# A change to a kernel

A Trainium2 kernel in raw Bass. Each change is traced through the code before it is run; then its result is given, and at the end why.

## The inputs

The reference program's inputs, by name, type and shape:

~~~text
x: float32 [3125, 256]
src: int32 [50000]
dst: int32 [50000]
edge_attr_128: float32 [50000, 128]
edge_attr_16: float32 [50000, 16]
edge_attr_64: float32 [50000, 64]
edge_weight1: float32 [50000, 1]
L0_gnn_W_in2f: float32 [256, 256]
L0_gnn_Wf1: float32 [64, 256]
L0_gnn_bf1: float32 [256]
L0_gnn_Wf2: float32 [256, 256]
L0_gnn_bf2: float32 [256]
L0_gnn_Wo1: float32 [256, 256]
L0_gnn_bo1: float32 [256]
L0_gnn_Wo2: float32 [256, 256]
L0_gnn_bo2: float32 [256]
L0_ffn_router_w: float32 [8, 256]
L0_ffn_w1: float32 [8, 256, 256]
L0_ffn_b1: float32 [8, 256]
L0_ffn_w2: float32 [8, 256, 256]
L0_ffn_b2: float32 [8, 256]
L1_gnn_W_l: float32 [256, 256]
L1_gnn_b_l: float32 [256]
L1_gnn_W_r: float32 [256, 256]
L1_gnn_b_r: float32 [256]
L1_gnn_W_e: float32 [16, 256]
L1_gnn_att: float32 [4, 64]
L1_gnn_W_res: float32 [256, 256]
L1_gnn_bias: float32 [256]
L1_ffn_Wg: float32 [256, 8]
L1_ffn_bg: float32 [8]
L1_ffn_W1: float32 [8, 256, 1024]
L1_ffn_b1: float32 [8, 1024]
L1_ffn_W2: float32 [8, 1024, 256]
L1_ffn_b2: float32 [8, 256]
L2_gnn_W1: float32 [256, 128]
L2_gnn_b1: float32 [128]
L2_gnn_W2: float32 [128, 64]
L2_gnn_b2: float32 [64]
L2_gnn_W3: float32 [64, 128]
L2_gnn_b3: float32 [128]
L2_gnn_W4: float32 [128, 256]
L2_gnn_b4: float32 [256]
L2_ffn_Wr: float32 [256, 8]
L2_ffn_br: float32 [8]
L2_ffn_W1: float32 [8, 256, 256]
L2_ffn_b1: float32 [8, 256]
L2_ffn_g1: float32 [8, 256]
L2_ffn_be1: float32 [8, 256]
L2_ffn_m1: float32 [8, 256]
L2_ffn_v1: float32 [8, 256]
L2_ffn_W2: float32 [8, 256, 256]
L2_ffn_b2: float32 [8, 256]
L2_ffn_g2: float32 [8, 256]
L2_ffn_be2: float32 [8, 256]
L2_ffn_m2: float32 [8, 256]
L2_ffn_v2: float32 [8, 256]
L2_ffn_Wo: float32 [8, 256, 256]
L2_ffn_bo: float32 [8, 256]
L3_gnn_Wn: float32 [256, 256]
L3_gnn_bn: float32 [256]
L3_gnn_We: float32 [256, 128]
L3_gnn_be: float32 [256]
L3_gnn_attn: float32 [1, 1, 256]
L3_ffn_gate_w: float32 [256, 8]
L3_ffn_gate_b: float32 [8]
L3_ffn_w1: float32 [8, 256, 1024]
L3_ffn_b1: float32 [8, 1024]
L3_ffn_w2: float32 [8, 1024, 256]
L3_ffn_b2: float32 [8, 256]
~~~

## The kernel

This version passes the check below. Parts that the changes do not touch are left out, as marked.

~~~python
from contextlib import ExitStack
import numpy as np
import concourse.bass as bass
from concourse import mybir
F32 = mybir.dt.float32
I32 = mybir.dt.int32
BF16 = mybir.dt.bfloat16
FP16 = mybir.dt.float16
U16 = mybir.dt.uint16
ALU = mybir.AluOpType
ACT = mybir.ActivationFunctionType
AX = mybir.AxisListType
P = 128
N = 3125
D = 256
DC = D // P
E = 50000
NT = -(-N // P)
NP = NT * P
TAIL = N - (NT - 1) * P
EC = E // P
EX = E - EC * P
PAIR = 2 * P
BATCH = 4
TWO = BATCH // 2
RING = 5
NB = -(-(E // PAIR + NT) // (TWO * RING)) * RING
# ... lines 28 to 35 left out
META = 4
SPAN = 512
# ... lines 38 to 40 left out
ITEMS = PAIRS + NT * (SPANS - 1)
UN = 5
NI = NT // UN
assert NT % UN == 0
def at(tensor, t, width):
    if isinstance(t, int):
        return tensor[:, t * width:(t + 1) * width]
    return tensor[:, bass.ds(t * width, width)]
class Placement:
    def __init__(self, nc, s, key, other, fields, weighted):
        self.key, self.other, self.fields, self.weighted = key, other, fields, weighted
        self.first = {}
        at_column = 0
        for name, width in fields:
# ... lines 55 to 57 left out
        self.width = at_column + META
        self.pos = self.meta = None
# ... lines 60 to 80 left out
    def sb(self, name, shape, dt=F32):
        return self.ctx.enter_context(self.nc.sbuf_tensor(f"{self.name}_{name}", shape, dt))
# ... lines 83 to 87 left out
class Net:
    def __init__(self, nc, arrays, ctx):
# ... lines 90 to 94 left out
        self.before = s.sb("before", [P, P])
# ... lines 96 to 98 left out
        self.columns = s.sb("columns", [P, P])
# ... lines 100 to 106 left out
        self.by_dst = Placement(nc, s, "dst", "src", (("edge_attr_128", 128), ("edge_attr_16", 16)), False)
# ... lines 108 to 111 left out
        self.counts = nc.dram_tensor("counts", [(ITEMS + P) * P, SPAN], U16, kind="Internal").ap()
# ... lines 113 to 116 left out
    def table(self, width):
        if width not in self.tables:
            self.tables[width] = self.nc.dram_tensor(f"table{width}", [NP, width], F32, kind="Internal").ap()
# ... lines 120 to 128 left out
def tiled(ap, width):
    return ap.rearrange("p (t d) -> p t d", d=width)
# ... lines 131 to 140 left out
        self.xn = s.sb("xn", [P, UN * D])
        self.xT = s.sb("xT", [P, UN * D])
# ... lines 143 to 148 left out
        self.normed = s.sem("normed")
# ... lines 150 to 184 left out
    def turn(self, pe, net, q, k, width=D, tick=None):
# ... lines 186 to 193 left out
    def keep(self, act, q, k, rows=P, chunks=DC):
# ... lines 195 to 199 left out
    def project(self, pe, q, k, out, weights, last=True):
# ... lines 201 to 204 left out
def setup(net):
# ... lines 206 to 244 left out
class Numbering:
    def __init__(self, s, shared, to, near, far, weight):
        self.to, self.near, self.far, self.weight = to, near, far, weight
# ... lines 248 to 273 left out
    def vector(self, dve, net):
        to, near, far = self.to, self.near, self.far
# ... lines 276 to 298 left out
        link(dve.tensor_copy(t["ahead"], t["ps"][:, 0, 0:NT]))
        link(dve.tensor_copy(t["count"], t["ps"][:, 1, 0:NT]))
        base, pairs, first = t["base"], t["pairs"], t["first"]
# ... lines 302 to 307 left out
        link(dve.scalar_tensor_tensor(base, first, float(PAIR), t["ahead"], ALU.mult, ALU.add))
        link(dve.tensor_scalar(base, base, -1.0, None, ALU.add))
        pos = (t["pos_a"], t["pos_b"])
# ... lines 311 to 345 left out
class CellNumbering:
    COLUMNS = 13
    GROUPS = EC // COLUMNS
# ... lines 349 to 352 left out
        self.to, self.near, self.far, self.weight, self.t = to, near, far, weight, shared
        assert self.COLUMNS * self.GROUPS == EC and self.OF_PART * self.COLUMNS == self.ROWS <= P and self.OF_PART % 2 == 0
        wide, cells, blocks = [P, EC + 1], [P, CELLS], [P, NT]
        self.key = s.sb("cell_key", wide)
# ... lines 357 to 361 left out
        self.before = s.sb("cell_before", [P, P], BF16)
# ... lines 363 to 385 left out
        self.first = s.sb("cell_first", blocks)
# ... lines 387 to 398 left out
        self.taken = s.sem("cell_taken")
# ... lines 400 to 417 left out
    def vector(self, dve, net):
        t, to, near, far = self.t, self.to, self.near, self.far
        key, a_i, b_i = self.key, t["part"], self.part_b
# ... lines 421 to 518 left out
    def tensor(self, pe, net):
        pe.sem_inc(self.hot_free, 2)
        pe.sem_inc(self.taken, 2)
# ... lines 522 to 550 left out
        for j in range(EC):
            g, c = divmod(j, self.COLUMNS)
            i, row = divmod(j, self.ROWS)
            if c == 0:
                pe.wait_ge(self.hot_ready, g + self.GROUPS + 2)
            out = self.ps[:, (g % 2 * self.COLUMNS + c) % 2, 0:CELLS]
            own = self.ident[0:self.ROWS, row:row + 1].to_broadcast([self.ROWS, P])
            pe.wait_ge(self.taken, j + 1)
            pe.matmul(out, self.before[:, :], self.hot[g % 2][:, c * KEYS:c * KEYS + CELLS], start=True, stop=False)
            pe.matmul(out, own, at(self.upto_high, i, CELLS), start=False, stop=False)
# ... lines 561 to 572 stand in the diff
        self.tick = s.sem(f"scatter_tick_{to.key}")
# ... lines 574 to 590 stand in the diff
        if self.placed is not None:
# ... lines 592 to 607 stand in the diff
                c = self.to.first[name]
                if j < EC:
                    rows = tiled(self.a[name][0:EC * P, :].rearrange("(p j) w -> p (j w)", p=P)[:, j * w:(j + w_j) * w], w)
                else:
                    rows = self.a[name][EC * P:E, :].unsqueeze(1)
                sp.dma_start(rec[:, :, c:c + w], rows).then_inc(self.left_loaded, 16)
    def scatter_left(self, pool):
        to = self.to
        pool.wait_ge(self.left_loaded, 16 * len(to.fields) * len(self.left))
        if self.placed is not None:
            pool.wait_ge(self.placed, self.chunks + 1)
        pool.sem_inc(self.tick, 1)
        for n, (j, w_j, p) in enumerate(self.left):
            pool.tensor_copy(tiled(self.rec[n][0:p, 0:w_j * to.width], to.width)[:, :, to.number:to.width],
                             to.meta[0:p, j * META:(j + w_j) * META].rearrange("p (j r) -> p j r", r=META))\
                .then_inc(self.left_copied, 1)
        pool.wait_ge(self.left_copied, len(self.left))
        for n, (j, w_j, p) in enumerate(self.left):
            for c in range(w_j):
# ... lines 627 to 633 stand in the diff
            to.pos = s.sb(f"pos_{to.key}", [P, EC + 1], I32)
            to.meta = s.sb(f"meta_{to.key}", [P, (EC + 1) * META])
            to.blanked = s.sem(f"blanked_{to.key}")
# ... lines 637 to 642 stand in the diff
def l0_gnn_nodes(net):
    nc, a = net.nc, net.a
    table = net.table(D)
    JC = 13
    CHUNKS = EC // JC
    DEEP = 3
    assert CHUNKS % DEEP == 0
    with ExitStack() as ctx:
# ... lines 651 to 657 left out
        by_dst = Numbering(s, shared, net.by_dst, dst, src, None)
        scatter = Scatter(s, net, net.by_src, JC, DEEP, CHUNKS, placed=by_src.pos_ready)
# ... lines 660 to 672 left out
        def _(sp):
            for name, into in (("src", src), ("dst", dst), ("edge_weight1", weight)):
                flat = a[name] if name != "edge_weight1" else a[name].rearrange("e o -> (e o)")
                sp.dma_start(into[:, 0:EC], flat[0:EC * P].rearrange("(p j) -> p j", p=P)).then_inc(ids_loaded, 16)
                sp.dma_start(into[0:EX, EC:EC + 1], flat[EC * P:E].rearrange("(p j) -> p j", j=1)).then_inc(ids_loaded, 16)
            sp.dma_start(wv, chunked(a["L0_gnn_W_in2f"])).then_inc(w_loaded, 16)
            sp.wait_ge(blank_step, 4)
            for to in (net.by_src, net.by_dst):
                sp.dma_start(to.records.rearrange("(p n t) r -> p n (t r)", p=P, t=BLANKS),
                             blank[to.key][:, :].unsqueeze(1).to_broadcast([P, ST // BLANKS, BLANKS * to.width])).then_inc(to.blanked, 16)
# ... lines 683 to 689 left out
            sp.wait_ge(net.by_dst.blanked, 16)
# ... lines 691 to 755 left out
class Gather:
    def __init__(self, s, net, placed, table, width, lo):
        self.net, self.placed, self.table, self.width, self.lo, self.n = net, placed, table, width, lo, placed.width - lo
        self.rec = [s.sb(f"rec{b}", [P, BATCH * self.n]) for b in range(RING)]
        self.idx = [s.sb(f"idx{b}", [P, BATCH], I32) for b in range(RING)]
        self.rows = [s.sb(f"rows{b}", [P, BATCH * width]) for b in range(RING)]
# ... lines 762 to 768 left out
        self.pool_tick = s.sem("pool_tick")
# ... lines 770 to 774 left out
    def load(self, sp, more=None):
        with sp.Fori(0, NB // RING) as i:
            for b in range(RING):
                self.load_batch(sp, i * RING + b, b)
                if more is not None:
                    more(sp, i * RING + b, b)
    def gather_batch(self, pool, q, b):
        pool.wait_ge(self.hot_ready, q + 1)
        pool.wait_ge(self.rows_free, q + 1)
        pool.sem_inc(self.pool_tick, 1)
        for k in range(BATCH):
            pool.indirect_dma_start(at(self.rows[b], k, self.width), None, self.table,
                                    bass.IndirectOffsetOnAxis(self.idx[b][:, k:k + 1], 0)).then_inc(self.rows_loaded[b], 16)
# ... lines 788 to 796 left out
    def columns(self, b, k, c, w):
# ... lines 798 to 832 left out
def block_of(eng, placed, pair):
    return eng.value_load(placed.block_row[0:1, bass.ds(pair, 1)], min_val=0, max_val=NT - 1)
def open_sums(net, pe, ps, opens):
    width = ps.shape[1]
    for lo in range(0, width, 512):
# ... lines 838 to 844 stand in the diff
    WIDE = BATCH * P
# ... lines 846 to 852 stand in the diff
        bf1_low = s.sb("bf1_low", [P, HC])
        bf1_cols = s.sb("bf1_cols", [P, HC * P])
# ... lines 855 to 866 left out
        loaded = s.sem("loaded")
# ... lines 868 to 999 left out
        def _(act):
# ... lines 1001 to 1007 left out
            def power(q, i, b):
                for c in range(HC):
                    act.wait_ge(hidden, HC * q + c + 1)
                    act.wait_ge(hid_ready, HC * q + c + 1)
                    act.activation(raised[c][:, :], ps_h[:, c, :], ACT.Abs, bias=bf1[:, c:c + 1]).then_inc(sized, 1)
# ... lines 1013 to 1015 left out
                for c in range(HC):
                    act.wait_ge(powered, HC * q + c + 1)
                    act.activation(raised[c][:, :], raised[c][:, :], ACT.Ln, bias=half[:, :], scale=0.5).then_inc(logged, 1)
# ... lines 1019 to 1027 left out
THIRD = (0, 1, 2, 0, 1)
def third_free(q):
# ... lines 1030 to 1042 stand in the diff
        bo1_low = s.sb("bo1_low", [P, DC])
        bo1_cols = s.sb("bo1_cols", [P, DC * P])
# ... lines 1045 to 1050 left out
        loaded = s.sem("loaded")
# ... lines 1052 to 1062 left out
        def _(sp):
# ... lines 1064 to 1068 left out
            for q in range(CHUNKS):
                scatter.load(sp, q, q // DEEP, q % DEEP)
            scatter.load_left(sp)
        @block.gpsimd
        def _(pool):
# ... lines 1074 to 1080 stand in the diff
            dve.wait_ge(loaded, 80)
            link(dve.memset(half[:, :], 0.5))
# ... lines 1083 to 1130 left out
        def _(act):
# ... lines 1132 to 1134 left out
            def power(t, i, b):
# ... lines 1136 to 1143 left out
                act.activation(raised[b][:, :], raised[b][:, :], ACT.Ln, bias=half[:, :], scale=0.5).then_inc(logged, 1)
            skewed(act, (0, lambda t, i, b: f.keep(act, t, b)), (2, power), ring=UN, total=NT)
GROUP = UN * P
# ... lines 1147 to 1149 left out
def moe(net, name, router, bias, layers, last, last_bias):
    nc, a = net.nc, net.a
    with ExitStack() as ctx:
        s = net.scope(name, ctx)
        xT = s.sb("xT", [P, DC * NP])
        logits = s.sb("logits", [P, NT * EXPERTS])
        mix = s.sb("mix", [P, NT * EXPERTS])
        moe_front(net, name, logits, router, xT=xT)
# ... lines 1158 to 1164 stand in the diff
        s = net.scope(name + "f", ctx)
        f = Front(s)
        rows = s.sb("rows", [EXPERTS, D])
# ... lines 1168 to 1172 left out
        copied = s.sem("copied")
        kept = s.sem("kept")
        logits_ready = s.sem("logits_ready")
        pool_tick = s.sem("pool_tick")
# ... lines 1177 to 1191 stand in the diff
                    if xn is not None:
                        pool.wait_ge(f.normed, t + 1)
                        pool.sem_inc(pool_tick, 1)
                        pool.tensor_copy(at(xn, t, D), at(f.xn, k, D)).then_inc(copied, 1)
                        continue
                    pool.wait_ge(f.xT_ready, UN + t + 1)
                    pool.sem_inc(pool_tick, 1)
                    for c in range(DC):
                        ins = pool.tensor_copy(xT[:, bass.ds(c * NP + t * P, P)], f.lhsT(k, c))
                    ins.then_inc(copied, 1)
        @block.vector
        def _(dve):
# ... lines 1204 to 1213 left out
            def normalize(t, i, k):
                if xn is not None:
                    dve.wait_ge(copied, t + 1)
# ... lines 1217 to 1219 left out
            def keep(t, i, k):
                if keeps_tokens:
                    dve.wait_ge(f.normed, t + 1)
                    dve.tensor_tensor(at(net.x, t, D), at(net.x, t, D), at(f.xn, k, D), ALU.add).then_inc(kept, 1)
            def logit(t, i, k):
                dve.wait_ge(f.projected, UN + t + 1)
                dve.sem_inc(dve_tick, 1)
                dve.tensor_copy(at(logits, t, EXPERTS), ps[:, THIRD[k], 0:EXPERTS]).then_inc(logits_ready, 1)
# ... lines 1228 to 1243 left out
        def _(act):
            f.start_scalar(act)
            f.root(act, net)
            with act.Fori(0, NI) as i:
                for k in range(UN):
                    t = i * UN + k
                    if xT is not None:
                        act.wait_ge(copied, t + 1)
# ... lines 1252 to 1262 left out
def softmax_experts(dve, link, act_exp, vals, best, out, total):
    link(dve.tensor_reduce(best[:, :], by_expert(vals), AX.X, ALU.max))
    link(dve.tensor_tensor(by_expert(out), by_expert(vals), over_experts(best), ALU.subtract))
    act_exp()
# ... lines 1267 to 1273 stand in the diff
            s = net.scope(name + "c", ctx)
            lg = s.sb("lg", [P, NT * EXPERTS])
# ... lines 1276 to 1287 left out
            loaded = s.sem("loaded")
# ... lines 1289 to 1294 left out
            if to:
                ahead = s.sb("ahead", [P, NT * EXPERTS])
                either = s.sb("either", [P, NT * EXPERTS])
                start = s.sb("start", [P, EXPERTS])
                groups = s.sb("groups", [P, EXPERTS])
                groups_i = s.sb("groups_i", [P, EXPERTS], I32)
                slot = s.sb("slot", [P, NT])
                room = s.sb("room", [P, NT])
                group_no_i = s.sb("group_no_i", [P, to.groups], I32)
# ... lines 1304 to 1314 stand in the diff
                act.wait_ge(to_power, 1)
                act.activation(power[:, :], power[:, :], ACT.Exp).then_inc(powered, 1)
# ... lines 1317 to 1322 left out
                        .then_inc(counted, 1)
            @block.gpsimd
# ... lines 1325 to 1330 stand in the diff
                def act_exp():
                    dve.sem_inc(to_power, 1)
                    dve.wait_ge(powered, 1)
                if bias is None:
                    link(dve.tensor_copy(lg[:, :], logits[:, :]))
# ... lines 1336 to 1426 left out
def moe_bias(net, name, mix, bias, acc):
    nc = net.nc
    with ExitStack() as ctx:
        s = net.scope(name + "b", ctx)
        rows = s.sb("rows", [EXPERTS, D])
# ... lines 1432 to 1435 left out
        loaded = s.sem("loaded")
        taken = s.sem("taken")
# ... lines 1438 to 1481 left out
def moe_experts(net, name, xT, mix, acc, layers, last):
# ... lines 1483 to 1488 left out
    with ExitStack() as ctx:
# ... lines 1490 to 1517 left out
        def load(sp, e, b):
            for l, (w, _, _) in enumerate(layers):
                k, n = a[w].shape[1], a[w].shape[2]
                flat = a[w].rearrange("e k n -> (e k) n")[bass.ds(e * k, k), :]
                sp.dma_start(w_in[l][b][:, :].rearrange("p (c n) -> p c n", n=n), chunked(flat)).then_inc(w_loaded[b], 16)
            k = last.shape[1]
            flat = last.rearrange("e k n -> (e k) n")[bass.ds(e * k, k), :]
            sp.dma_start(tiled(w_out[b][:, :], D), chunked(flat)).then_inc(w_loaded[b], 16)
# ... lines 1526 to 1578 left out
        def _(act):
# ... lines 1580 to 1585 left out
            with act.Fori(0, EXPERTS // 2) as i:
                for b in range(2):
# ... lines 1588 to 1595 left out
                    with act.Fori(0, NI) as g:
                        q = e * NI + g
                        for l, (_, vs, func) in enumerate(layers):
# ... lines 1599 to 1601 left out
                            for c in range(halves[l]):
                                half, m = divmod(c, widths[l + 1])
                                act.wait_ge(products, q * H + starts[l] + c + 1)
                                act.activation(hT[l][:, m * GROUP + half * PART:m * GROUP + (half + 1) * PART],
                                               ps_h[:, c % 4, 0:PART], func,
                                               bias=own[l][0][:, m:m + 1],
# ... lines 1608 to 1610 left out
        def _(dve):
# ... lines 1612 to 1622 left out
            for l, (_, vs, _) in enumerate(layers):
                if len(vs) > 1:
                    bias, gain, shift, mean, var = (t[:, :] for t in vec[l])
# ... lines 1626 to 1640 left out
SLICE = 2 * P
class Counting:
    EACH = 12
    HOTS = 3
    HALF = PAIRS // 2
    def __init__(self, s, net, groups):
        self.net, self.placed, self.groups = net, net.by_src, groups
# ... lines 1648 to 1653 left out
        self.meta = net.work[0:self.HALF, 7 * self.run:7 * self.run + 2 * PAIR * 2]
# ... lines 1655 to 1779 left out
    def store(self, act, g, b, u):
        n = g * self.EACH + u
        act.wait_ge(self.total_ready, n + 2)
        act.dma_start(self.net.counts[bass.ds(n * P, P), :], self.total[b * self.EACH + u][:, :]).then_inc(self.total_stored[b], 16)
    def end_scalar(self, act):
        for n in range(2):
            act.wait_ge(self.total_stored[n], 16 * self.EACH * (self.groups // 2 + 1))
class Dispatch:
    def __init__(self, net, s, choices, groups, capacity):
        self.choices, self.groups, self.capacity = choices, groups, capacity
        self.slot_in = [s.sb(f"slot_in{c}", [P, NT], I32) for c in range(choices)]
        self.slot_out = [s.sb(f"slot_out{c}", [P, NT], I32) for c in range(choices)] if capacity else self.slot_in
        self.weight = [s.sb(f"weight{c}", [P, NT]) for c in range(choices)]
# ... lines 1793 to 1809 stand in the diff
    with ExitStack() as ctx:
        s = net.scope(name + "s", ctx)
        scattered = s.sem("scattered")
        if counting:
            ps = s.ps("ps", [P, 7, 512])
        block = ctx.enter_context(nc.Block())
        if counting:
# ... lines 1817 to 1826 left out
        def _(pool):
            if counting:
                counting.prepare_pool(pool)
            pool.wait_ge(net.tokens_cleared, 16)
            pool.sem_inc(net.tick, 1)
            for t in range(NT):
                rows = P if t < NT - 1 else TAIL
                for c in range(to.choices):
                    pool.indirect_dma_start(to.tokens, bass.IndirectOffsetOnAxis(to.slot_in[c][0:rows, t:t + 1], 0),
# ... lines 1836 to 1842 stand in the diff
    BANKS = FC // 2
    TILES = SLICE // P
    with ExitStack() as ctx:
# ... lines 1846 to 1848 left out
        rows = [s.sb(f"rows{b}", [P, TILES * D]) for b in range(2)]
        xT = [s.sb(f"xT{b}", [P, DC * SLICE]) for b in range(2)]
# ... lines 1851 to 1860 left out
        loaded = s.sem("loaded")
# ... lines 1862 to 1874 left out
        dve_tick = s.sem("dve_tick")
# ... lines 1876 to 1881 stand in the diff
            return eng.value_load(to.expert_row[0:1, bass.ds(g, 1)], min_val=0, max_val=EXPERTS - 1)
        def of_expert(w, e):
            return chunked(a[w].rearrange("e k n -> (e k) n")[bass.ds(e * a[w].shape[1], a[w].shape[1]), :])
        @block.sync
        def _(sp):
# ... lines 1887 to 1892 stand in the diff
                             to.tokens[bass.ds(g * SLICE, SLICE), :].rearrange("(t p) d -> p t d", p=P)).then_inc(rows_loaded[b], 16)
                sp.wait_ge(hidden, (g + 1) * BANKS)
                sp.dma_start(w_in[b][:, :].rearrange("p (c n) -> p c n", c=DC), of_expert(w1, e)).then_inc(w_in_loaded[b], 16)
            def load_out(g, i, b):
                e = expert_of(sp, g)
# ... lines 1898 to 1903 stand in the diff
            pe.sem_inc(hidden, 2 * BANKS)
            pe.sem_inc(outs, 2 * TILES)
            if counting:
                counting.start_tensor(pe)
# ... lines 1908 to 1954 left out
            def last(g, i, b):
# ... lines 1956 to 1959 left out
        def _(act):
# ... lines 1961 to 1965 left out
            def activate(g, i, b):
                e = expert_of(act, g)
                act.wait_ge(outs, (g + 1) * TILES)
                for n in range(BANKS):
                    act.wait_ge(hidden, (g + 2) * BANKS + n + 1)
                    act.sem_inc(act_tick, 1)
                    for m in (2 * n, 2 * n + 1):
                        ins = act.activation(at(hT[b], m, SLICE), ps_h[:, n, (m % 2) * SLICE:(m % 2 + 1) * SLICE], func,
                                             bias=b1_cols[:, bass.ds(e * FC + m, 1)])
                    ins.then_inc(active, 1)
            def store(g, i, b):
                if counting:
                    for u in range(counting.EACH):
                        counting.store(act, g, b, u)
            skewed(act, (0, activate), (1, store), **run)
            if counting:
                counting.end_scalar(act)
        @block.vector
        def _(dve):
# ... lines 1985 to 1989 left out
            def keep(g, i, b):
                dve.wait_ge(turned, g + 3)
                dve.wait_ge(hidden, (g + 1) * BANKS)
                dve.tensor_copy(xT[b][:, :], ps_t[:, :]).then_inc(xT_ready, 1)
# ... lines 1994 to 2021 left out
            def last(g, i, b):
                if isinstance(g, int) and g == to.groups - 1:
                    put_out(g, i, b, lambda t: None)
            if counting:
                counting.start_vector(dve)
            skewed(dve, (1, count_first), (0, keep), (1, finish), (2, last), **run)
        @block.gpsimd
        def _(pool):
            def store(g, i, b):
                pool.wait_ge(y_ready, (g + 2) * TILES)
# ... lines 2032 to 2037 stand in the diff
            skewed(pool, (0, store), **run)
def moe_combine(net, name, to):
    nc = net.nc
    LARGEST = float(np.finfo(np.float32).max)
    with ExitStack() as ctx:
        s = net.scope(name + "o", ctx)
        rows = [s.sb(f"rows{c}", [P, NT * D]) for c in range(to.choices)]
        fixed = s.sb("fixed", [P, 3])
        chain = s.sem("chain")
        gathered = [s.sem(f"gathered{i}") for i in range(NI)]
# ... lines 2048 to 2050 left out
        def _(pool):
            for t in range(NT):
                for c in range(to.choices):
                    pool.indirect_dma_start(at(rows[c], t, D), None, to.outputs,
                                            bass.IndirectOffsetOnAxis(to.slot_out[c][:, t:t + 1], 0)).then_inc(gathered[t // UN], 16)
        @block.vector
        def _(dve):
            if not to.capacity:
                for t in range(NT):
                    if t % UN == 0:
                        dve.wait_ge(gathered[t // UN], 16 * to.choices * UN)
                    for c in range(to.choices):
                        if c:
                            dve.wait_ge(step, t * (to.choices - 1) + c)
# ... lines 2065 to 2084 left out
CAPACITY = max(1, -(-5 * N // (4 * EXPERTS)))
ROOM = -(-CAPACITY // SLICE) * SLICE
# ... lines 2087 to 2093 stand in the diff
def l2_ffn(net):
    def names(n):
# ... lines 2096 to 2098 left out
def l3_ffn(net):
    moe_sparse(net, "l3f", net.a["L3_ffn_gate_w"], net.a["L3_ffn_gate_b"], "capacity", 1, EXPERTS * ROOM // SLICE,
               "L3_ffn_w1", "L3_ffn_b1", ACT.Relu, "L3_ffn_w2", "L3_ffn_b2")
ATTR_PRODUCTS = ((0, 0), (0, 1), (0, 2), (1, 0), (1, 1), (1, 2), (2, 0), (2, 1))
def edge_means(net):
# ... lines 2104 to 2108 left out
    with ExitStack() as ctx:
        s = net.scope("means", ctx)
        n = placed.width - lo
        rec = [s.sb(f"rec{b}", [P, BATCH * n]) for b in range(RING)]
# ... lines 2113 to 2122 left out
        loaded = [s.sem(f"loaded{b}") for b in range(RING)]
# ... lines 2124 to 2144 left out
        def _(sp):
            def load(q, i, b):
                sp.wait_ge(turned, q + 1)
                sp.dma_start(tiled(rec[b][:, :], n), batch_records(placed.records, q, lo, placed.width))\
                    .then_inc(loaded[b], 16)
            def keep(q, i, b):
                sp.wait_ge(kept, RING + q + 1)
                sp.dma_start(net.attr_parts[bass.ds(q * P, P), :], partsT[b][:, :]).then_inc(stored[b], 16)
# ... lines 2153 to 2175 left out
        def _(act):
            act.sem_inc(kept, RING)
            def first(q, i, b):
# ... lines 2179 to 2194 left out
        def _(dve):
# ... lines 2196 to 2205 left out
            def last(q, i, b):
# ... lines 2207 to 2220 left out
def gat_edges(net, name, heads, each, table, lo, logits_of, tops=None):
# ... lines 2222 to 2227 left out
    with ExitStack() as ctx:
# ... lines 2229 to 2265 left out
        logits = logits_of(s, g, ps_x, nodehot, logit, logit_ready, nodehot_ready)
# ... lines 2267 to 2432 left out
class L1Logits:
    SLOPE = 0.2
    def __init__(self, net, xr, att, s, g, ps_x, nodehot, logit, logit_ready, nodehot_ready):
        self.net, self.xr, self.att, self.g = net, xr, att, g
# ... lines 2437 to 2442 left out
        self.loaded = s.sem("we_loaded")
# ... lines 2444 to 2451 left out
        self.pool_tick = s.sem("e_pool_tick")
    def load(self, sp):
        sp.dma_start(self.we[:, :], self.net.a["L1_gnn_W_e"]).then_inc(self.loaded, 16)
        sp.wait_ge(self.split_step, 5)
        for n, (_, part) in enumerate(ATTR_PRODUCTS):
            sp.dma_start(self.we_parts[n * 16:(n + 1) * 16, :], self.we_part[part][:, :]).then_inc(self.parts_laid, 16)
# ... lines 2458 to 2520 left out
def l1_gnn(net):
# ... lines 2522 to 2535 left out
def l1_nodes(net, xr, res, att, own_logit):
# ... lines 2537 to 2540 left out
    with ExitStack() as ctx:
# ... lines 2542 to 2551 left out
        loaded = s.sem("loaded")
# ... lines 2553 to 2573 left out
        def _(dve):
# ... lines 2575 to 2580 left out
            def left(t, i, k):
# ... lines 2582 to 2586 left out
                dve.tensor_tensor(at(res, t, D), ps[:, THIRD[k], 512:512 + D], bs["bias"][:, :], ALU.add)
# ... lines 2588 to 2690 left out
def gcn_dense(net, hs):
    nc, a = net.nc, net.a
    WIDE = 10
    HALF = SPAN // 2
# ... lines 2695 to 2705 left out
    with ExitStack() as ctx:
        s = net.scope("l2d", ctx)
        counts = [s.sb(f"counts{b}", [P, SPAN], U16) for b in range(NT)]
# ... lines 2709 to 2715 left out
        bias = {n: s.sb(n, [P, 1]) for n in ("L2_gnn_b1", "L2_gnn_b2")}
# ... lines 2717 to 2720 left out
        loaded = s.sem("loaded")
# ... lines 2722 to 2733 left out
        taken = s.sem("taken")
# ... lines 2735 to 2843 left out
        def _(dve):
# ... lines 2845 to 2849 left out
            def scale(n):
# ... lines 2851 to 2857 left out
                for h in range(2 if halved(c, g) else 1):
                    own, first = slice(h * k_in, (h + 1) * k_in), g * SPAN + h * HALF
# ... lines 2860 to 2941 left out
        loaded = s.sem("loaded")
# ... lines 2943 to 2977 left out
def l2_gnn(net):
# ... lines 2979 to 2981 left out
class L3Logits:
    SLOPE = 0.01
    def __init__(self, net, wide, s, g, ps_x, nodehot, logit, logit_ready, nodehot_ready):
        self.net, self.wide, self.g, self.logit, self.logit_ready = net, wide, g, logit, logit_ready
# ... lines 2986 to 2989 left out
    def load(self, sp):
        pass
# ... lines 2992 to 3027 left out
def l3_gnn(net):
# ... lines 3029 to 3034 left out
def l3_nodes(net, wide):
# ... lines 3036 to 3038 left out
    with ExitStack() as ctx:
# ... lines 3040 to 3056 left out
        loaded = s.sem("loaded")
# ... lines 3058 to 3082 left out
        def _(dve):
# ... lines 3084 to 3097 left out
            def bias(t, i, k):
# ... lines 3099 to 3107 left out
            def finish(t, i, k):
                dve.wait_ge(dotted, t + 1)
                dve.tensor_scalar(h[:, bass.ds(t * W + D, 1)], dot[:, k:k + 1], const[:, :], None, ALU.add).then_inc(h_ready, 1)
# ... lines 3111 to 3138 left out
def l3_finish(net):
    nc = net.nc
    W = D + 1
    with ExitStack() as ctx:
# ... lines 3143 to 3147 left out
        acc = tiled(net.work[:, 0:NT * W], W)
        @block.vector
        def _(dve):
            link = Chain(dve, chain)
            link(dve.tensor_scalar(share[:, :], acc[:, :, D], 1e-16, None, ALU.add))
# ... lines 3153 to 3159 stand in the diff
        for stage in STAGES:
            stage(net)
# ... lines 3162 to 3175 left out
def kernel(**inputs):
# ... lines 3177 to 3180 left out
    for name, value in inputs.items():
        arrays[f"in_{name}"] = np.ascontiguousarray(value)
        aps[name] = nc.dram_tensor(f"in_{name}", value.shape, mybir.dt.from_np(arrays[f"in_{name}"].dtype),
                                   kind="ExternalInput").ap()
# ... lines 3185 to 3188 left out
~~~

## The check

Each version is built for the chip and then run in the instruction-level simulator with its race detector on. The run must end, and the outputs must be finite and agree with the reference within bounds. A version can fail by a data race, a semaphore race, a deadlock, NaN or inf, wrong values, a read of memory that it has not written, or a refusal by the build. The simulator fills memory that was never written with NaN and refuses most reads of bytes that still belong to an earlier tile.

## Change 1, to the kernel above

~~~diff
--- before.py
+++ after.py
@@ -561,12 +561,12 @@
             pe.matmul(out, own, at(self.upto_low, i, CELLS), start=False, stop=True).then_inc(self.run_ready, 1)
 class Scatter:
     def __init__(self, s, net, to, columns, ring, chunks, first=0, last=True, placed=None):
-        self.to, self.a, self.columns, self.ring, self.chunks = to, net.a, columns, ring, chunks
+        self.to, self.a, self.ring, self.chunks, self.first = to, net.a, ring, chunks, first
+        self.columns = (columns,) * ring if isinstance(columns, int) else columns
         self.placed = placed
-        assert first % columns == 0
-        self.ahead = first // columns
-        self.rec = [s.sb(f"rec_{to.key}{b}", [P, columns * to.width]) for b in range(ring)]
-        self.pos_at = [s.sb(f"pos_at_{to.key}{b}", [P, columns], I32) for b in range(ring)]
+        assert len(self.columns) == ring and chunks % ring == 0
+        self.rec = [s.sb(f"rec_{to.key}{b}", [P, self.columns[b] * to.width]) for b in range(ring)]
+        self.pos_at = [s.sb(f"pos_at_{to.key}{b}", [P, self.columns[b]], I32) for b in range(ring)]
         self.loaded = [s.sem(f"loaded_{to.key}{b}") for b in range(ring)]
         self.scattered = [s.sem(f"scattered_{to.key}{b}") for b in range(ring)]
         self.copied = s.sem(f"copied_{to.key}")
@@ -574,17 +574,22 @@
         self.left_loaded = s.sem(f"left_loaded_{to.key}")
         self.left_copied = s.sem(f"left_copied_{to.key}")
         self.left_scattered = s.sem(f"left_scattered_{to.key}")
-        done = first + chunks * columns
-        self.left = [(j, min(columns, EC - j), P) for j in range(done, EC, columns)] + [(EC, 1, EX)] if last else []
+        done = first + chunks // ring * sum(self.columns)
+        self.left = []
+        if last:
+            most = self.columns[0]
+            self.left = [(j, min(most, EC - j), P) for j in range(done, EC, most)] + [(EC, 1, EX)]
+    def taken(self, i, b, width):
+        start, n = (i * sum(self.columns) + sum(self.columns[0:b]) + self.first) * width, self.columns[b] * width
+        return slice(start, start + n) if isinstance(i, int) else bass.ds(start, n)
     def load(self, sp, q, i, b):
         if not isinstance(i, int) or i:
-            sp.wait_ge(self.scattered[b], i * 16 * self.columns)
+            sp.wait_ge(self.scattered[b], i * 16 * self.columns[b])
         rec = tiled(self.rec[b][:, :], self.to.width)
         for name, w in self.to.fields:
             c = self.to.first[name]
             rows = self.a[name][0:EC * P, :].rearrange("(p j) w -> p (j w)", p=P)
-            sp.dma_start(rec[:, :, c:c + w], tiled(rows[:, bass.ds((q + self.ahead) * (self.columns * w), self.columns * w)], w))\
-                .then_inc(self.loaded[b], 16)
+            sp.dma_start(rec[:, :, c:c + w], tiled(rows[:, self.taken(i, b, w)], w)).then_inc(self.loaded[b], 16)
     def scatter(self, pool, q, i, b):
         to = self.to
         pool.wait_ge(self.loaded[b], (i + 1) * 16 * len(to.fields))
@@ -592,16 +597,16 @@
             pool.wait_ge(self.placed, q + 1)
         pool.sem_inc(self.tick, 1)
         pool.tensor_copy(tiled(self.rec[b][:, :], to.width)[:, :, to.number:to.width],
-                         at(to.meta, q + self.ahead, self.columns * META).rearrange("p (j r) -> p j r", r=META)).then_inc(self.copied, 1)
-        pool.tensor_copy(self.pos_at[b][:, :], at(to.pos, q + self.ahead, self.columns)).then_inc(self.copied, 1)
+                         to.meta[:, self.taken(i, b, META)].rearrange("p (j r) -> p j r", r=META)).then_inc(self.copied, 1)
+        pool.tensor_copy(self.pos_at[b][:, :], to.pos[:, self.taken(i, b, 1)]).then_inc(self.copied, 1)
         pool.wait_ge(self.copied, 2 * q + 2)
         pool.sem_inc(self.tick, 1)
-        for j in range(self.columns):
+        for j in range(self.columns[b]):
             pool.indirect_dma_start(to.records, bass.IndirectOffsetOnAxis(self.pos_at[b][:, j:j + 1], 0),
                                     at(self.rec[b], j, to.width), None).then_inc(self.scattered[b], 16)
     def load_left(self, sp):
-        for b in range(self.ring):
-            sp.wait_ge(self.scattered[b], self.chunks // self.ring * 16 * self.columns)
+        for b in range(self.ring if self.chunks else 0):
+            sp.wait_ge(self.scattered[b], self.chunks // self.ring * 16 * self.columns[b])
         for n, (j, w_j, p) in enumerate(self.left):
             rec = tiled(self.rec[n][0:p, 0:w_j * self.to.width], self.to.width)
             for name, w in self.to.fields:
@@ -627,7 +632,7 @@
                 pool.indirect_dma_start(to.records, bass.IndirectOffsetOnAxis(to.pos[0:p, j + c:j + c + 1], 0),
                                         self.rec[n][0:p, c * to.width:(c + 1) * to.width], None).then_inc(self.left_scattered, 16)
         pool.wait_ge(self.left_scattered, 16 * sum(w_j for _, w_j, _ in self.left))
-def l0_gnn(net):
+def layer_0(net):
     with ExitStack() as ctx:
         s = net.scope("l0", ctx)
         for to in (net.by_src, net.by_dst):
@@ -637,6 +642,7 @@
         l0_gnn_nodes(net)
         l0_gnn_edges(net)
         l0_gnn_update(net)
+        l0_ffn(net)
 def batch_records(records, q, lo, hi):
     rows = records[bass.ds(q * (BATCH * P), BATCH * P), :]
     return rows.rearrange("(t p) r -> p t r", p=P)[:, :, lo:hi]
@@ -838,7 +844,17 @@
         n = min(512, width - lo)
         ins = pe.matmul(ps[:, lo:lo + n], net.zeros[:, 0:P], net.zeros[:, 0:n], start=opens, stop=not opens)
     return ins
-BESIDE = EC // NB * NB
+class Beside:
+    EDGES = (2, 1, 2, 1, 2)
+    UPDATE, UPDATES = 5, 15
+    FRONT = 7
+    GROUP, GROUPS = 3, 32
+    of_edges = NB // RING * sum(EDGES)
+    of_update = of_edges + UPDATE * UPDATES
+    of_front = of_update + FRONT * NI
+    of_groups = of_front + GROUP * GROUPS
+    LEFT = EC - of_groups
+    assert 0 < LEFT <= 12
 def l0_gnn_edges(net):
     nc, a = net.nc, net.a
     HC = D // P
@@ -846,7 +862,7 @@
     with ExitStack() as ctx:
         s = net.scope("l0e", ctx)
         g = Gather(s, net, net.by_src, net.table(D), D, 0)
-        scatter = Scatter(s, net, net.by_dst, BESIDE // NB, RING, NB, last=False)
+        scatter = Scatter(s, net, net.by_dst, Beside.EDGES, RING, NB, last=False)
         wf1 = s.sb("wf1", [64, D])
         wf2 = s.sb("wf2", [P, HC * D])
         bf1 = s.sb("bf1", [P, HC])
@@ -1030,13 +1046,12 @@
     return UN + q - 1
 def l0_gnn_update(net):
     nc, a = net.nc, net.a
-    JC = 10
     DEEP = 3
-    CHUNKS = (EC - BESIDE) // JC // DEEP * DEEP
+    CHUNKS = Beside.UPDATES
     with ExitStack() as ctx:
         s = net.scope("l0u", ctx)
         f = Front(s)
-        scatter = Scatter(s, net, net.by_dst, JC, DEEP, CHUNKS, first=BESIDE)
+        scatter = Scatter(s, net, net.by_dst, Beside.UPDATE, DEEP, CHUNKS, first=Beside.of_edges, last=False)
         wo1 = s.sb("wo1", [P, DC * D])
         wo2 = s.sb("wo2", [P, DC * D])
         bo1 = s.sb("bo1", [P, DC])
@@ -1074,7 +1089,6 @@
             with pool.Fori(0, CHUNKS // DEEP) as i:
                 for b in range(DEEP):
                     scatter.scatter(pool, i * DEEP + b, i, b)
-            scatter.scatter_left(pool)
         @block.vector
         def _(dve):
             link = Chain(dve, set_up)
@@ -1158,7 +1172,7 @@
         choose("all")(net, name, logits, bias, mix)
         moe_bias(net, name, mix, a[last_bias], net.x)
         moe_experts(net, name, xT, mix, net.x, layers, a[last])
-def moe_front(net, name, logits, router, keeps_tokens=False, xT=None, xn=None):
+def moe_front(net, name, logits, router, keeps_tokens=False, xT=None, xn=None, beside=None):
     nc, a = net.nc, net.a
     by_expert = router.shape[0] == EXPERTS
     with ExitStack() as ctx:
@@ -1177,15 +1191,28 @@
         dve_tick = s.sem("dve_tick")
         block = ctx.enter_context(nc.Block())
         wv = w[:, :].rearrange("p (c n) -> p c n", c=DC)
+        scatter = Scatter(s, net, beside, Beside.FRONT, NI, NI, first=Beside.of_update, last=False) if beside else None
         @block.sync
         def _(sp):
             if by_expert:
                 sp.dma_start(rows[:, :], router).then_inc(w_loaded, 16)
             else:
                 sp.dma_start(wv, chunked(router)).then_inc(w_loaded, 16)
+            if beside:
+                for b in range(NI):
+                    scatter.load(sp, b, 0, b)
+                scatter.load_left(sp)
         @block.gpsimd
         def _(pool):
             pool.sem_inc(copied, UN)
+            if beside:
+                for t in range(NT):
+                    pool.wait_ge(f.normed, t + 1)
+                    pool.sem_inc(pool_tick, 1)
+                    pool.tensor_copy(at(xn, t, D), at(f.xn, t % UN, D)).then_inc(copied, 1)
+                    if t % UN == UN - 1:
+                        scatter.scatter(pool, t // UN, 0, t // UN)
+                return
             with pool.Fori(0, NI) as i:
                 for k in range(UN):
                     t = i * UN + k
@@ -1267,7 +1294,7 @@
     link(dve.tensor_reduce(total[:, :], by_expert(out), AX.X, ALU.add))
     link(dve.reciprocal(total[:, :], total[:, :]))
     link(dve.tensor_tensor(by_expert(out), by_expert(out), over_experts(total), ALU.mult))
-def choose(kind):
+def choose(kind, beside=None):
     def stage(net, name, logits, bias, mix):
         nc = net.nc
         with ExitStack() as ctx:
@@ -1304,11 +1331,14 @@
                 group_no = s.sb("group_no", [P, to.groups])
                 number = s.sb("number", [P, to.groups])
                 numbered = s.sem("numbered")
+            scatter = Scatter(s, net, beside, Beside.LEFT, 2, 0, first=Beside.of_groups) if beside else None
             block = ctx.enter_context(nc.Block())
             @block.sync
             def _(sp):
                 if bias is not None:
                     sp.dma_start(bias_row[:, :], spread(bias)).then_inc(loaded, 16)
+                if beside:
+                    scatter.load_left(sp)
             @block.scalar
             def _(act):
                 power = {"probs": probs, "pair": total, "all": probs, "capacity": probs}[kind]
@@ -1325,6 +1355,8 @@
             def _(pool):
                 if to:
                     pool.iota(group_no_i[:, :], pattern=[[1, to.groups]], base=0, channel_multiplier=0).then_inc(numbered, 1)
+                if beside:
+                    scatter.scatter_left(pool)
             @block.vector
             def _(dve):
                 link = Chain(dve, chain)
@@ -1793,17 +1825,18 @@
         self.expert_row = s.sb("expert_row", [P, groups], I32)
         self.tokens = net.dispatch["tokens"][0:groups * SLICE, :]
         self.outputs = net.dispatch["outputs"][0:groups * SLICE, :]
-def moe_sparse(net, name, router, bias, kind, choices, groups, w1, b1, func, w2, b2, keeps_tokens=False, counts=False):
+def moe_sparse(net, name, router, bias, kind, choices, groups, w1, b1, func, w2, b2, keeps_tokens=False, counts=False,
+               beside=None):
     with ExitStack() as ctx:
         s = net.scope(name, ctx)
         xn = s.sb("xn", [P, NT * D])
         logits = s.sb("logits", [P, NT * EXPERTS])
         to = Dispatch(net, s, choices, groups, kind == "capacity")
-        moe_front(net, name, logits, router, keeps_tokens, xn=xn)
-        choose(kind)(net, name, logits, bias, to)
+        moe_front(net, name, logits, router, keeps_tokens, xn=xn, beside=beside)
+        choose(kind, beside)(net, name, logits, bias, to)
         counting = Counting(s, net, groups) if counts else None
         moe_scatter(net, name, xn, to, counting)
-        moe_groups(net, name, to, w1, b1, func, w2, b2, counting)
+        moe_groups(net, name, to, w1, b1, func, w2, b2, counting, beside)
         moe_combine(net, name, to)
 def moe_scatter(net, name, xn, to, counting):
     nc = net.nc
@@ -1836,7 +1869,7 @@
                                             xn[0:rows, t * D:(t + 1) * D], None, bounds_check=to.groups * SLICE - 1,
                                             oob_is_err=False).then_inc(scattered, 16)
             pool.wait_ge(scattered, 16 * NT * to.choices)
-def moe_groups(net, name, to, w1, b1, func, w2, b2, counting):
+def moe_groups(net, name, to, w1, b1, func, w2, b2, counting, beside=None):
     nc, a = net.nc, net.a
     F = a[w1].shape[2]
     FC = F // P
@@ -1876,6 +1909,8 @@
         act_tick = s.sem("act_tick")
         pe_tick = s.sem("pe_tick")
         pool_tick = s.sem("pool_tick")
+        scatter = Scatter(s, net, beside, Beside.GROUP, 2, Beside.GROUPS, first=Beside.of_front, last=False) if beside else None
+        assert beside is None or to.groups == Beside.GROUPS
         block = ctx.enter_context(nc.Block())
         run = dict(ring=2, total=to.groups)
         def expert_of(eng, g):
@@ -1887,6 +1922,8 @@
             sp.dma_start(b1_rows[:, :], a[b1].rearrange("e (c p) -> (e c) p", p=P)).then_inc(loaded, 16)
             sp.dma_start(b2_all[:, :], spread(a[b2].rearrange("e d -> (e d)"))).then_inc(loaded, 16)
             def load_in(g, i, b):
+                if beside:
+                    scatter.load(sp, g, i, b)
                 e = expert_of(sp, g)
                 sp.wait_ge(turned, g + 1)
                 sp.dma_start(tiled(rows[b][:, :], D),
@@ -1898,6 +1935,8 @@
                 sp.wait_ge(outs, (g + 1) * TILES)
                 sp.dma_start(w_out[b][:, :].rearrange("p (c n) -> p c n", c=FC), of_expert(w2, e)).then_inc(w_out_loaded[b], 16)
             skewed(sp, (0, load_in), (1, load_out), **run)
+            if beside:
+                scatter.load_left(sp)
         @block.tensor
         def _(pe):
             pe.sem_inc(turned, 2)
@@ -2032,6 +2071,8 @@
                 pool.sem_inc(pool_tick, 1)
                 pool.dma_start(to.outputs[bass.ds(g * SLICE, SLICE), :].rearrange("(t p) d -> p t d", p=P),
                                tiled(y[b][:, :], D)).then_inc(stored[b], 16)
+                if beside:
+                    scatter.scatter(pool, g, i, b)
                 pool.wait_ge(stored[b], i * 16 + 16)
                 pool.sem_inc(y_free, 1)
             pool.sem_inc(y_free, 2)
@@ -2087,7 +2128,7 @@
 assert ROOM // SLICE == 2
 def l0_ffn(net):
     moe_sparse(net, "l0f", net.a["L0_ffn_router_w"], None, "probs", 2, 2 * N // SLICE + EXPERTS,
-               "L0_ffn_w1", "L0_ffn_b1", ACT.Gelu, "L0_ffn_w2", "L0_ffn_b2", keeps_tokens=True)
+               "L0_ffn_w1", "L0_ffn_b1", ACT.Gelu, "L0_ffn_w2", "L0_ffn_b2", keeps_tokens=True, beside=net.by_dst)
 def l1_ffn(net):
     moe_sparse(net, "l1f", net.a["L1_ffn_Wg"], net.a["L1_ffn_bg"], "pair", 2, 2 * N // SLICE + EXPERTS,
                "L1_ffn_W1", "L1_ffn_b1", ACT.Gelu, "L1_ffn_W2", "L1_ffn_b2", counts=True)
@@ -3153,7 +3194,7 @@
             link(dve.reciprocal(share[:, :], share[:, :]))
             link(dve.tensor_tensor(tiled(out[:, :], D), acc[:, :, 0:D], share[:, :].unsqueeze(2).to_broadcast([P, NT, D]), ALU.mult))
             link(dve.scalar_tensor_tensor(net.x[:, :], out[:, :], 0.0, net.x[:, :], ALU.max, ALU.add))
-STAGES = (setup, l0_gnn, l0_ffn, edge_means, l1_gnn, l1_ffn, l2_gnn, l2_ffn, l3_gnn, l3_ffn)
+STAGES = (setup, layer_0, edge_means, l1_gnn, l1_ffn, l2_gnn, l2_ffn, l3_gnn, l3_ffn)
 def build(nc, arrays, out):
     with ExitStack() as ctx:
         net = Net(nc, arrays, ctx)
~~~

### Trace

1. The hunks, in order.
- `Scatter.__init__`: per-slot column counts, `first` in columns, new `left`; touches `rec`, `pos_at`.
- `taken`, `load`, `scatter`, `load_left`: start column from `i` and `b`; waits scaled by `columns[b]`.
- `layer_0`: `l0_ffn` moves inside scope "l0", so `pos`, `meta`, `blanked` live longer.
- `Beside`: a column budget replaces `BESIDE`.
- `l0_gnn_edges`: columns (2,1,2,1,2). `l0_gnn_update`: 15 chunks of 5, no left part.
- `moe_front`: a five-slot scatter on SP and Pool, Pool loop unrolled.
- `choose`: the left columns. `moe_sparse`: passes `beside`.
- `moe_groups`: a two-slot scatter in `load_in` and `store`.
- `l0_ffn`, `STAGES`: wiring.

2. Column budget. E = 50000 gives EC = 390 and EX = 80. NT = 25. E // 256 + 25 = 220, so NB = 22·5 = 110. `of_edges` = 22·8 = 176, `of_update` = 251, `of_front` = 286, `of_groups` = 286 + 96 = 382, LEFT = 8. The assert holds. The intervals 0–175, 176–250, 251–285, 286–381, 382–389 and column 390 tile all edges, with none missed or repeated.

3. `taken` in the edges. For i = 0 the slots start at 0, 2, 3, 5, 6. For i = 11 they start at 88, 90, 91, 93, 94. For i = 21, b = 4 the start is 168 + 6 = 174, length 2, ending at 176. Is `i` the ring trip there? The calling lines are left out, but `(i + 1) * 16 * len(to.fields)` was already an exact count of trips on `loaded[b]`, so `i` has that meaning. Closed.

4. Nodes and update. The nodes call has columns 13, ring 3, 30 chunks: `done` = 10·39 = 390, and `left` = [(390, 1, 80)], as before; `taken(9, 2)` starts at 351 + 26 = 377 and ends at 390. The update has i = 0..4 and starts 176 + 15i + 5b; the last is 176 + 60 + 10 = 246, ending at 251. Does removing `scatter_left` lose the completion wait? `load_left` on SP waits `scattered[b]` for 5·16·5 = 400, exactly what 5 trips of 5 DMAs give. Closed.

5. `moe_front`. Loads use i = 0, so no reuse wait; starts are 251 + 7b, ending at 286 for b = 4. Pool waits `loaded[b]` ≥ 32 (two fields), copies meta and positions, then waits `copied` ≥ 2q + 2 with q = 0..4. Each slot gets 7·16 = 112 increments, and SP waits 112. SP's loads do not wait on Pool, so no cycle arises. The unrolled copy waits `normed` ≥ t + 1 and reads slot `t % UN`, the same slots and 25 increments of `copied` as the loop. `return` leaves only the Pool function. Closed.

6. `choose`. Columns (8, 8), chunks 0, first 382: `left` = [(382, 8, 128), (390, 1, 80)], two entries for two `rec` slots. `load_left` skips the ring waits and issues four loads, 64 increments; Pool waits 16·2·2 = 64. The meta copies cover columns 382..390 of 391. The final wait is 16·9 = 144, matched by 8 + 1 DMAs. The operands are SBUF on Pool, legal.

7. Lifetimes and space. `pos` and `meta` of `by_dst` are read in `l0_ffn`, and scope "l0" now encloses it; they were written in `l0_gnn_nodes`. The longer life costs 2·(1564 + 6256) = 15640 bytes per partition. Record width is 144 + 4 = 148, so the front adds 5·7·148·4 = 20720 bytes and the groups 2·3·148·4 = 3552. The base totals are left out, so no sum can be formed.

8. `moe_groups`, counts. With 32 groups and ring 2, `stored[b]` waits `i * 16 + 16`, so i = g // 2. Starts are 286 + 6i + 3b; the last is 286 + 90 + 3 = 379, ending at 382. `scattered[b]` gains 48 per trip and `load` waits 48·i. Counts agree.

9. `moe_groups`, order. `load_in(g)` now begins with `scatter.load(sp, g, i, b)`. For g = 2 that is i = 1, b = 0: SP waits `scattered[0]` ≥ 48. Those come only from `scatter.scatter(pool, 0, 0, 0)`, inside Pool's `store(0)`, behind `pool.wait_ge(y_ready, (g + 2) * TILES)`. So SP cannot fetch the token rows of group 2 before y of group 0 is ready. Earlier, `load_in(2)` waited only on `turned` ≥ 3 and `hidden` ≥ 3·BANKS, which with starts of 2 and 2·BANKS mean group 0 turned and its hidden product done. Can y of group 0 be ready without the rows of group 2?

10. When y is written. The Vector queue runs `skewed(dve, (1, count_first), (0, keep), (1, finish), (2, last), **run)`. `last` calls `put_out` only for `g == to.groups - 1`, two steps after that group's `keep`. A separate drain at skew 2 for the final group alone indicates that every other group's `put_out` is made while the next group is handled: `put_out(g)` inside a function called for g + 1, at step g + 2. The body of `finish` is left out. If the call sits in `finish`, step 2 is count_first(1), keep(2), finish(1), so `keep(2)` stands ahead of `put_out(0)`.

11. What `keep(2)` needs. It waits `turned` ≥ 5; with the start of 2 that means group 2 has been turned, so its rows must have been loaded by `load_in(2)`, held at the `scattered[0]` wait. The cycle would be: SP `load_in(2)` → `scattered[0]` → Pool `store(0)` → `y_ready` → Vector `put_out(0)`, behind `keep(2)` → `turned` → rows of group 2 → SP. The Trainium skill gives the Vector queue strict FIFO, so `put_out(0)` cannot overtake `keep(2)`.

12. Could TensorE or other placements open the cycle? TensorE also has a `last(g, i, b)`, which fits a second product delayed in the same way, and its matmuls start and finish in program order; its `skewed` line is left out. If its turning of group 2 precedes the second product of group 0, that is a second cycle. Only a `put_out` in `count_first`, ahead of `keep`, together with a TensorE order of output before turn, would avoid both. SP does not overtake either: its `load_out(1)` stands behind `load_in(2)`. The slots number two, so the third load must wait on the first scatter.

13. Rest of the hunk. Pool's scatter between the store DMA and the `stored[b]` wait uses separate buffers and semaphores, and the closing `load_left` waits 16·48 = 768 per slot, which 16 trips give. These close.

14. Weighing. The partition of edges, the counters and the lifetimes close. The fault is in step 9: a two-deep ring whose release comes from the tail of a three-stage pipeline is placed in front of the loads that feed its head. On the printed skews it is met at group 2 on every schedule, provided `put_out` is delayed as `last` indicates; the left-out bodies of `finish` and the TensorE order leave some doubt. The forecast is a deadlock in `moe_groups` of `l0_ffn`.

Verdict before the run: it deadlocks (chance of passing: 30 in 100).

### Result

The version deadlocked.

~~~text
DeadlockException: Deadlock detected!
simulate(): machine quiescent with 5 timeline(s) still parked — deadlock:
  Core 0: SP waits for PL, PL waits for DVE, DVE waits for PE, PE waits for SP.
  The program has branches, so an instruction said to be still to come may never run.
  Core 0: SP is stuck at I-38437 (FusedRegOps, just before kernel.py:592): l0fg_scattered_dst0 (Sem128) is 0 and must be >= 48. PL I-9837 (DMACopy, kernel.py:605) would add 16, but comes 7 instructions after I-9827, where PL is stuck; 5 more instructions would add to it.
  Core 0: PL is stuck at I-9827 (EventSemaphore, just before kernel.py:2072): l0fg_y_ready (Sem118) is 2 and must be >= 4. DVE I-9728 (TensorTensor, kernel.py:2040) would add 1, but comes 10 instructions after I-9699, where DVE is stuck; 7 more instructions would add to it.
  Core 0: DVE is stuck at I-9699 (RegisterAlu, just before kernel.py:2032): l0fg_turned (Sem113) is 4 and must be >= 5. PE I-9461 (Matmult, kernel.py:1956) would add 1, but comes 5 instructions after I-38460, where PE is stuck; 1 more instruction would add to it.
  Core 0: PE is stuck at I-38460 (FusedRegOps, just before kernel.py:1956): l0fg_rows_loaded0 (Sem107) is 16 and must be >= 32. SP I-9272 (DMACopy, kernel.py:1929) would add 16, but comes 10 instructions after I-38437, where SP is stuck.
  Core 0: ACT is stuck at I-9618 (RegisterAlu, just before kernel.py:2012): l0fg_outs (Sem117) is 4 and must be >= 6. PE I-9470 (Matmult, kernel.py:1979) would add 1, but comes 9 instructions after I-38460, where PE is stuck; 7 more instructions would add to it.
~~~

## Trying a fix

Step 9 found it. `l0fg_scattered_dst0` at 0 of 48 holds SP in `load_in(2)`; PL lacks `l0fg_y_ready` 4, DVE `l0fg_turned` 5, PE `l0fg_rows_loaded0` 32. The load reusing slot 0 must follow the token-row and `w_in` loads; there `i` keeps its meaning.

~~~diff
--- before.py
+++ after.py
@@ -1923,6 +1923,4 @@
             sp.dma_start(b2_all[:, :], spread(a[b2].rearrange("e d -> (e d)"))).then_inc(loaded, 16)
             def load_in(g, i, b):
-                if beside:
-                    scatter.load(sp, g, i, b)
                 e = expert_of(sp, g)
                 sp.wait_ge(turned, g + 1)
@@ -1931,4 +1929,6 @@
                 sp.wait_ge(hidden, (g + 1) * BANKS)
                 sp.dma_start(w_in[b][:, :].rearrange("p (c n) -> p c n", c=DC), of_expert(w1, e)).then_inc(w_in_loaded[b], 16)
+                if beside:
+                    scatter.load(sp, g, i, b)
             def load_out(g, i, b):
                 e = expert_of(sp, g)
~~~

With the rows of group 2 issued first, TensorE can turn them, produce `outs` for group 0, and release Vector and Pool. `w_out` of group 0 was issued a step earlier. `load_out(1)` still stands behind the scatter wait, a risk only if group 0's output needs group 1's weights, which the message's order makes unlikely. Counts and space stay the same; a race in the newly reached code remains possible, but the reuse waits order both slots. Chance of passing: 86 in 100.

The patched version passed the check.

The patched version passed, though not run on a chip: the cycle is gone and nothing it hid fails. The patch cures the fault; record loads now follow the `turned` and `hidden` waits, giving up their earlier issue. "must follow the token-row and `w_in` loads" is too strong: the cycle names only the rows, and no run tested a place between the two. The TensorE order in the forecast rested on left-out lines.

## Why change 1 failed

The deciding rule comes from the code and the message: each engine meets its waits in program order, so a wait that stands ahead of the work its own release needs can never be met.

Before the change `load_in` held no scatter. It waited only for `turned` and `hidden`, which for a group two steps back need no rows of the group being loaded.

A chip would hang too: the Trainium skill's page "Debugging Trainium Hangs" lists an unsatisfiable set of semaphore waits as a cause of hangs.

The trace in hindsight. The forecast was right. Step 10 inferred the place of `put_out` from `last`, with the body of `finish` left out; the message confirms that the `y_ready` increment comes 10 instructions after Vector's stuck wait. Step 12 left the TensorE order open; the message settles it, since the PE increment of `outs` comes 9 instructions after its wait for the rows. The patched version passed with the counts of steps 8 and 13 unchanged.

Step 7 is false in "the front adds 5·7·148·4 = 20720 bytes" and "the groups 2·3·148·4 = 3552": `pos_at` adds 140 and 24, so the buffers come to 20860 and 3576. The verdict does not rest on it.

To carry over. When a ring's load is put in front of the loads that feed a software pipeline, and its release behind a wait on that pipeline's output, run the first reuse of a slot by hand and check that the output needed does not depend on the loads now queued behind it.
